# A change to a kernel

A Trainium2 kernel in raw Bass. Each change is traced through the code before it is run; then its result is given, and at the end why.

## The inputs

From the reference program:

~~~python
kernel_name = 'mk_macaron_d1_jaxref_r8_6e96cd'
~~~

The reference program's inputs, by name, type and shape:

~~~text
L0_attn_x: float32 [4, 1024, 256]
L0_attn_WQ: float32 [2048, 256]
L0_attn_bQ: float32 [2048]
L0_attn_WK: float32 [512, 256]
L0_attn_bK: float32 [512]
L0_attn_WV: float32 [512, 256]
L0_attn_bV: float32 [512]
L0_attn_proj: float32 [2048, 256]
L0_ffn_w_gate_router: float32 [8, 256]
L0_ffn_w_gate_proj: float32 [8, 96, 256]
L0_ffn_w_up_proj: float32 [8, 96, 256]
L0_ffn_w_down_proj: float32 [8, 256, 96]
~~~

## The kernel

This version passes the check below. Parts that the changes do not touch are left out, as marked.

~~~python
from contextlib import ExitStack
import numpy as np
import concourse.bass as bass
from concourse import mybir
F32 = mybir.dt.float32
F32R = mybir.dt.float32r
BF16 = mybir.dt.bfloat16
U32 = mybir.dt.uint32
ALU = mybir.AluOpType
ACT = mybir.ActivationFunctionType
AX = mybir.AxisListType
P = 128
B, T, D = 4, 1024, 256
KD = D // P
TILES = B * T // P
E, FE = 8, 96
F = E * FE
FB = F // P
CT = 4
# ... lines 20 to 23 left out
QT = T // P
EPS = 1e-5
MASKED = -3.0e38
def need(eng, sem, value):
    if isinstance(value, int) and value <= 0:
        return
    eng.wait_ge(sem, value)
class Chain:
    def __init__(self, nc, eng, sem, base, spare):
        self.nc, self.eng, self.sem, self.base, self.spare, self.n = nc, eng, sem, base, spare, 0
    def link(self, ins):
        self.n += 1
        ins.then_inc(self.sem, 1)
    def settle(self):
        self.eng.wait_ge(self.sem, self.base + self.n)
    def settle_first(self):
        self.settle()
        self.nc.vector.memset(self.spare, 0.0)
def split_terms(hi_a, lo_a, hi_b, lo_b):
    return [(hi_a, hi_b), (hi_a, lo_b), (lo_a, hi_b)]
def as_f32(ap):
    return ap.bitcast(F32)
def prep_buffers(sb):
    return {
        "stats": sb("stats", [P, CT, 6]), "mv": sb("mv", [P, CT, 2]), "veps": sb("veps", [P, CT]),
        "rstd": sb("rstd", [P, CT]), "xn": sb("xn", [P, CT, D]),
        "xt_hi": sb("xt_hi", [P, 2, KD, CN], F32R), "xt_lo": sb("xt_lo", [P, 2, KD, CN], F32R),
        "lg_t": sb("lg_t", [2 * E, CN]), "lg": sb("lg", [P, CT, E]),
        "top": sb("top", [P, CT, 8]), "top_i": sb("top_i", [P, CT, 8], U32), "top_f": sb("top_f", [P, CT, 2]),
        "gap": sb("gap", [P, CT]), "th": sb("th", [P, CT]), "spare": sb("spare", [P, 1]),
        "prob": sb("prob", [P, CT, 2]), "one1": sb("one1", [P, CT, E]), "one2": sb("one2", [P, CT, E]),
        "wtok": sb("wtok", [P, CT, E]), "wsp": sb("wsp", [P, CT, 2, E], F32R),
# ... lines 56 to 70 stand in the diff
    def rstd_of(self, pool, c):
        nc, buf = self.nc, self.buf
        pool.wait_ge(self.stats_done, c + 1)
        nc.gpsimd.tensor_tensor(buf["veps"][:, :], buf["mv"][:, :, 1], self.consts["eps"][:, :],
                                ALU.add).then_inc(self.pstep, 1)
# ... lines 76 to 90 stand in the diff
    def statistics(self, dve, c):
        nc, buf = self.nc, self.buf
        if self.x_in is not None:
            dve.wait_ge(self.x_in, 16 * (c + 1))
        chain = Chain(nc, dve, self.statstep, CT * c, buf["spare"][:, :])
        for k in range(CT):
            chain.link(nc.vector.bn_stats(buf["stats"][:, k, :], self.x[:, c * CT + k, :]))
        chain.settle_first()
        for k in range(CT):
            last = nc.vector.bn_aggr(buf["mv"][:, k, :], buf["stats"][:, k, :])
        last.then_inc(self.stats_done, 1)
    def normalise(self, dve, c):
        buf = self.buf
        dve.wait_ge(self.rstd_done, c + 1)
        need(dve, self.xt_made, KD * c)
        for k in range(CT):
            last = self.nc.vector.tensor_scalar(buf["xn"][:, k, :], self.x[:, c * CT + k, :], buf["mv"][:, k, 0:1],
                                                buf["rstd"][:, k:k + 1], ALU.subtract, ALU.mult)
        last.then_inc(self.xn_done, 1)
    def xt_low(self, dve, c, par, k, bank):
        dve.wait_ge(self.xt_hi_done, KD * c + k + 1)
        self.nc.vector.tensor_tensor(self.buf["xt_lo"][:, par, k, :], bank, as_f32(self.buf["xt_hi"][:, par, k, :]),
                                     ALU.subtract).then_inc(self.xt_lo_done, 1)
    def top_two(self, dve, c, bank):
        nc, buf = self.nc, self.buf
        lg, top, top_i = buf["lg"], buf["top"], buf["top_i"]
        chain = Chain(nc, dve, self.vstep, self.VSTEPS * c, buf["spare"][:, :])
        dve.wait_ge(self.lg_tok_made, c + 1)
        chain.link(nc.vector.tensor_copy(lg[:, :, :], bank[:, 0:CT * E].rearrange("p (k e) -> p k e", e=E)))
        chain.settle_first()
        for k in range(CT):
            chain.link(nc.vector.max(top[:, k, :], lg[:, k, :]))
        chain.settle()
        nc.vector.tensor_tensor(buf["gap"][:, :], top[:, :, 0], top[:, :, 1], ALU.subtract).then_inc(self.gap_done, 1)
        for k in range(CT):
            last = nc.vector.max_index(top_i[:, k, :], top[:, k, :], lg[:, k, :])
        chain.link(last)
        chain.settle()
        chain.link(nc.vector.tensor_copy(buf["top_f"][:, :, :], top_i[:, :, 0:2]))
        chain.settle()
        i8 = self.consts["iota"][:, :].rearrange("p (k e) -> p k e", e=E)
# ... lines 132 to 158 stand in the diff
            pe.wait_ge(self.xt_lo_done, KD * c + k)
        self.transpose(c, k, bank)
    def transpose(self, c, k, bank):
        for t in range(CT):
            last = self.nc.tensor.transpose(bank[:, t * P:(t + 1) * P], self.buf["xn"][:, t, k * P:(k + 1) * P],
                                            self.consts["ident"][:, :])
        last.then_inc(self.xt_made, 1)
    def logits(self, pe, c, par, bank):
        pe.wait_ge(self.xt_lo_done, KD * (c + 1))
        terms = [(k, self.buf[xt]) for xt in ("xt_hi", "xt_lo") for k in range(KD)]
        for i, (k, xt) in enumerate(terms):
            last = self.nc.tensor.matmul(bank[0:2 * E, :], self.w["rt"][:, k, :], xt[:, par, k, :],
                                         start=i == 0, stop=i == len(terms) - 1)
        last.then_inc(self.lg_made, 1)
    def logits_by_token(self, pe, c, bank):
        pe.wait_ge(self.lg_t_done, c + 1)
        for t in range(CT):
            last = self.nc.tensor.matmul(bank[:, t * E:(t + 1) * E], self.buf["lg_t"][:, t * P:(t + 1) * P],
                                         self.consts["pair"][:, :], start=True, stop=True)
        last.then_inc(self.lg_tok_made, 1)
    def weights_by_feature(self, pe, c, bank):
        pe.wait_ge(self.wsp_done, c + 1)
        for t in range(CT):
            last = self.nc.tensor.transpose(bank[0:2 * E, t * P:(t + 1) * P],
                                            as_f32(self.buf["wsp"][:, t, :, :]).rearrange("p a e -> p (a e)"),
                                            self.consts["ident"][:, :])
        last.then_inc(self.wt_made, 1)
def moe_phase(nc, name, x, consts, w, banks, prep, load=None, store=None, fold=None, after=None):
    put_off = fold is None
    ident, sel, pair, iota = consts["ident"], consts["sel"], consts["pair"], consts["iota"]
    with ExitStack() as ctx:
        def sb(n, shape, dt=F32):
            return ctx.enter_context(nc.sbuf_tensor(f"{name}_{n}", shape, dt))
        def sem(n):
            return ctx.enter_context(nc.semaphore(f"{name}_{n}"))
        xt_hi, xt_lo, wt = prep.buf["xt_hi"], prep.buf["xt_lo"], prep.buf["wt"]
# ... lines 195 to 201 left out
        wb_ps, dn_ps, misc_ps = banks["q"][0][:, :], [banks["q"][1], banks["q"][2]], banks["q"][3][:, :]
# ... lines 203 to 207 left out
        if load is not None:
            raw_gu = sb("raw_gu", [P, KD, 2 * F])
            raw_dn = sb("raw_dn", [P, FB, D])
            raw_rt = sb("raw_rt", [P, KD, E])
            raw_sel = sb("raw_sel", [2 * E, FB, P], BF16)
# ... lines 213 to 219 left out
            parts = [(rt_in, raw_rt[:, :, :], w["rt"][:, :, 0:E], w["rt"][:, :, E:2 * E])]
# ... lines 221 to 226 left out
        if load is not None or store is not None:
            @block.sync
            def _(sp):
                if load is not None:
# ... lines 231 to 235 left out
                    for n in ("ident_b", "mask_b"):
                        sp.dma_start(consts[n][:, :], load[n]).then_inc(att_in, 16)
# ... lines 238 to 247 left out
                    for t, n in stores:
                        sp.wait_ge(dn_free, t + n + 2)
                        sp.dma_start(store["out"][:, t:t + n, :], x[:, t:t + n, :]).then_inc(store["sem"], 16)
                    sp.wait_ge(store["sem"], 16 * len(stores))
        @block.gpsimd
        def _(pool):
            if load is not None:
                nc.gpsimd.memset(consts["eps"][:, :], EPS).then_inc(prep.consts_set, 1)
                nc.gpsimd.memset(consts["mhalf"][:, :], -0.5).then_inc(prep.consts_set, 1)
# ... lines 257 to 264 stand in the diff
                    flat = total.rearrange("p g d -> p (g d)")
                    pool.wait_ge(rep_in[i], 16 * (R - 1))
                    for r in range(R - 1):
                        nc.gpsimd.tensor_tensor(flat, flat, repeats[r], ALU.add).then_inc(folded, 1)
                        pool.wait_ge(folded, i * (R - 1) + r + 1)
                bq = load["attn"]["bq"][0]
                for r in range(1, R):
                    nc.gpsimd.tensor_tensor(bq[:, 0, :], bq[:, 0, :], bq[:, r, :], ALU.add).then_inc(folded, 1)
                    pool.wait_ge(folded, 2 * (R - 1) + r)
                after.rstd_of(pool, 0)
        @block.scalar
        def _(act):
            if load is not None:
# ... lines 278 to 286 left out
                def weight_high(n):
                    arrived, raw, high, _ = parts[n]
                    act.wait_ge(arrived, 16)
                    nc.scalar.activation(high, raw, ACT.Copy).then_inc(whigh, 1)
            def silu(c, fb):
                n = c * FB + fb
                act.wait_ge(gate_made, n + 1)
                need(act, gu_done, n - 1)
                nc.scalar.activation(sg[:, fb % 2, :], gate_ps[fb % 2], ACT.Silu).then_inc(silu_done, 1)
            def hi(c, par, fb):
                act.wait_ge(hid_done, c * FB + fb + 1)
                nc.scalar.activation(h_hi[:, par, fb, :], hid[:, fb % 2, :], ACT.Copy).then_inc(hi_done, 1)
            def chunk(c, par, last, first=False):
                if load is None or not first:
                    silu(c, 0)
                    if first:
                        prep.xt_high(act, c + 1, 1 - par, 0, misc_ps)
                    silu(c, 1)
                    hi(c, par, 0)
                    if first:
                        prep.xt_high(act, c + 1, 1 - par, 1, misc_ps)
                    hi(c, par, 1)
                if not last and not first:
                    prep.xt_high(act, c + 1, 1 - par, 0, misc_ps)
                    prep.xt_high(act, c + 1, 1 - par, 1, misc_ps)
                silu(c, 2)
                if not last:
                    prep.logits_out(act, c + 1, misc_ps)
                hi(c, par, 2)
                silu(c, 3)
# ... lines 317 to 323 stand in the diff
                    prep.weights_out(act, c + 1, 1 - par, misc_ps)
                hi(c, par, 5)
            if load is not None:
                for n in range(UP_READY):
                    weight_high(n)
                prep.xt_high(act, 0, 0, 0, misc_ps)
                prep.xt_high(act, 0, 0, 1, banks["q"][0][:, :])
                prep.logits_out(act, 0, misc_ps)
# ... lines 332 to 338 stand in the diff
                hi(0, 0, 0)
                prep.xt_high(act, 1, 1, 1, misc_ps)
                hi(0, 0, 1)
                weight_high(UP_READY)
            chunk(0, 0, False, first=True)
            with act.Fori(0, (CHUNKS - 2) // 2) as j:
                chunk(2 * j + 1, 1, False)
                chunk(2 * j + 2, 0, False)
            chunk(CHUNKS - 1, 1, True)
# ... lines 348 to 350 left out
        def _(dve):
            if load is not None:
                def weight_low(n):
                    _, raw, high, low_part = parts[n]
                    dve.wait_ge(whigh, n + 1)
                    nc.vector.tensor_tensor(low_part, raw, as_f32(high), ALU.subtract).then_inc(wlow, 1)
            def gate_up(c, fb):
# ... lines 358 to 360 left out
                nc.vector.tensor_tensor(gu[:, fb % 2, :], sg[:, fb % 2, :], up_ps[fb % 2], ALU.mult).then_inc(gu_done, 1)
            def weigh(c, fb):
# ... lines 363 to 365 left out
                nc.vector.tensor_tensor(hid[:, fb % 2, :], gu[:, fb % 2, :], wb_ps, ALU.mult).then_inc(hid_done, 1)
            def low(c, par, fb):
                n = c * FB + fb
                dve.wait_ge(hi_done, n + 1)
                nc.vector.tensor_tensor(h_lo[:, par, fb, :], hid[:, fb % 2, :], as_f32(h_hi[:, par, fb, :]),
                                        ALU.subtract).then_inc(lo_done, 1)
            def residual(c, k):
                dve.wait_ge(dn_made, CT * c + k + 1)
                nc.vector.tensor_tensor(x[:, c * CT + k, :], dn_ps[k % 2][:, 0:D], x[:, c * CT + k, :],
                                        ALU.add).then_inc(dn_free, 1)
            def chunk(c, par, first, last):
                opened = first and load is not None
                if not last and not first:
# ... lines 379 to 381 left out
                if not first:
                    low(c - 1, 1 - par, FB - 1)
                weigh(c, 0)
                if first:
                    prep.xt_low(dve, c + 1, 1 - par, 0, misc_ps)
                elif not last:
                    prep.normalise(dve, c + 1)
                gate_up(c, 1)
                low(c, par, 0)
                weigh(c, 1)
                if first:
                    prep.xt_low(dve, c + 1, 1 - par, 1, misc_ps)
                low(c, par, 1)
                if opened:
                    weight_low(UP_READY)
# ... lines 397 to 404 stand in the diff
                low(c, par, 2)
                weigh(c, 3)
                if not last:
                    prep.top_two(dve, c + 1, misc_ps)
# ... lines 409 to 416 stand in the diff
            nc.vector.memset(prep.buf["spare"][:, :], 0.0).then_inc(dn_free, 2)
            if load is not None:
                prep.statistics(dve, 0)
                for n in range(GATE_READY - 1):
                    weight_low(n)
                prep.normalise(dve, 0)
                weight_low(GATE_READY - 1)
                prep.xt_low(dve, 0, 0, 0, misc_ps)
                prep.xt_low(dve, 0, 0, 1, banks["q"][0][:, :])
                for n in range(GATE_READY, UP_READY):
                    weight_low(n)
                prep.statistics(dve, 1)
# ... lines 429 to 435 stand in the diff
                chunk(2 * j + 1, 1, False, False)
                chunk(2 * j + 2, 0, False, False)
            chunk(CHUNKS - 1, 1, False, True)
            low(CHUNKS - 1, 1, FB - 1)
            if fold is not None:
                after.statistics(dve, 0)
                after.normalise(dve, 0)
                fold.dve(dve)
            else:
# ... lines 445 to 449 left out
        def _(pe):
# ... lines 451 to 456 left out
            def gate(c, par, fb):
                need(pe, silu_done, c * FB + fb - 1)
                product(gate_ps[fb % 2], slice(fb * P, (fb + 1) * P), par).then_inc(gate_made, 1)
            def up(c, par, fb):
                need(pe, gu_done, c * FB + fb - 1)
                product(up_ps[fb % 2], slice(F + fb * P, F + (fb + 1) * P), par).then_inc(up_made, 1)
            def weight(c, par, fb):
                need(pe, hid_done, c * FB + fb)
# ... lines 465 to 482 left out
            def chunk(c, par, first, last):
                if not (first and load is not None):
                    hidden(c, par, 0)
                if first:
                    prep.transposes(pe, c + 1, 0, misc_ps)
                if not (first and load is not None):
                    hidden(c, par, 1)
                else:
                    weight(c, par, 1)
                if first:
                    prep.transposes(pe, c + 1, 1, misc_ps)
# ... lines 494 to 501 stand in the diff
                hidden(c, par, 3)
                if not last:
                    prep.logits_by_token(pe, c + 1, misc_ps)
                hidden(c, par, 4)
                hidden(c, par, 5)
                if not last:
                    prep.weights_by_feature(pe, c + 1, misc_ps)
            if load is not None:
                pe.wait_ge(id_in, 16)
                prep.transposes(pe, 0, 0, misc_ps)
                prep.transposes(pe, 0, 1, banks["q"][0][:, :])
                pe.wait_ge(wlow, GATE_READY)
                prep.logits(pe, 0, 0, misc_ps)
                gate(0, 0, 0)
                pe.wait_ge(small_in, 16 * 3)
                prep.logits_by_token(pe, 0, misc_ps)
# ... lines 518 to 521 left out
                prep.weights_by_feature(pe, 0, misc_ps)
# ... lines 523 to 529 left out
            if fold is not None:
# ... lines 531 to 534 left out
                pe.wait_ge(after.xn_done, 1)
# ... lines 536 to 542 left out
class Fold:
# ... lines 544 to 552 left out
    def pe(self, pe, used):
# ... lines 554 to 572 left out
        group(s1[:, 0:D], [(bv[:, g:g + 1].broadcast_to([P, P]), proj[:, g, :]) for g in gs])
        group(s1[:, D:D + 1], [(bq[:, 0, g:g + 1].broadcast_to([P, P]), bk[:, g:g + 1]) for g in gs]).then_inc(self.made, 1)
    def act(self, act):
        q3 = self.banks["q"][3][:, :].rearrange("p (m n) -> p m n", m=KD)
        s0 = self.banks["s"][0][:, :].rearrange("p (m n) -> p m n", m=KD)
        copy = self.nc.scalar.activation
        act.wait_ge(self.made, 1)
        copy(self.a_hi[:, :, :], q3, ACT.Copy).then_inc(self.high, 1)
        act.wait_ge(self.made, 2)
        copy(self.b_f[:, :, 0:D], s0[:, :, 0:D], ACT.Copy, scale=HS ** -0.5).then_inc(self.high, 1)
        copy(self.b_f[:, :, D:D + 1], s0[:, :, D:D + 1], ACT.Copy).then_inc(self.high, 1)
        act.wait_ge(self.high, 3)
        act.wait_ge(self.pad, 1)
        copy(self.b_hi[:, :, :], self.b_f[:, :, :], ACT.Copy).then_inc(self.high, 1)
    def dve(self, dve):
# ... lines 588 to 592 left out
        vector.tensor_tensor(self.a_lo[:, :, :], q3, as_f32(self.a_hi[:, :, :]), ALU.subtract)
        dve.wait_ge(self.made, 3)
        vector.tensor_copy(self.y_bias[:, :], s1[:, D + 1:D + 1 + KD])
        vector.tensor_scalar(self.v_bias[:, 0:D], s1[:, 0:D], HS ** -0.5, None, ALU.mult)
        vector.tensor_copy(self.v_bias[:, D:D + 1], s1[:, D:D + 1])
        dve.wait_ge(self.high, 4)
        vector.tensor_tensor(self.b_lo[:, :, :], self.b_f[:, :, :], as_f32(self.b_hi[:, :, :]), ALU.subtract)
def first_transposes_banks(banks):
    return [banks["q"][0][:, :], banks["s"][1][:, CN:]]
def attention_phase(nc, x, consts, fold, banks, first, prep):
    ident = consts["ident"]
    STEPS = B * QT
    AHEAD = CT
    VW = fold.VW
    RING = (QT + AHEAD) // CT
    VR = QT + 2
    a_hi, a_lo, b_hi, b_lo, y_bias, v_bias = fold.a_hi, fold.a_lo, fold.b_hi, fold.b_lo, fold.y_bias, fold.v_bias
    groups = [(i + CT) // CT for i in range(QT)]
    GROUPS = sum(groups)
    def group0(g):
        return g // QT * GROUPS + sum(groups[:g % QT])
    def place(t):
        return t // CT % RING, slice(t % CT * P, (t % CT + 1) * P)
    with ExitStack() as ctx:
        def sb(n, shape, dt=F32):
            return ctx.enter_context(nc.sbuf_tensor(f"att_{n}", shape, dt))
# ... lines 619 to 625 stand in the diff
        v_f = sb("v_f", [P, 2, D])
        v_hi, v_lo = sb("v_hi", [P, VR, D], F32R), sb("v_lo", [P, VR, D], F32R)
        shift = sb("shift", [P, STEPS])
        neg_max, bias = sb("neg_max", [P, 2]), sb("bias", [P, 2])
        prob = sb("prob", [P, 2, T])
        total, inv = sb("total", [P, 2]), sb("inv", [P, 2])
        pt_hi, pt_lo = sb("pt_hi", [P, QT, P], F32R), sb("pt_lo", [P, QT, P], F32R)
        first.buf = {**first.buf, "xt_hi": xt_hi, "xt_lo": xt_lo}
        s_ps, pt_ps = banks["s"], banks["q"][0:2]
# ... lines 635 to 637 left out
            return s_ps[(g + 1) % 2][:, CN:]
        def other_pt(g):
            return groups[(g - 1) % QT] == 1
        def t_ps(t):
            g = t - AHEAD
            bank = before_ps(g) if g % 2 == 0 else pt_ps[group0(g) % 2] if other_pt(g) else v_ps
            return bank[:, 0:D]
        def y_ps(p, m):
            return before_ps(2 * p - 1)[:, m * 2 * P:(m + 1) * 2 * P]
# ... lines 647 to 653 stand in the diff
        v_made, shift_done, v_f_done, v_hi_done, v_done = (sem(n) for n in ("v_made", "shift_done", "v_f_done", "v_hi_done", "v_done"))
# ... lines 655 to 686 stand in the diff
                four, cols = place(t)
                act.wait_ge(t_made, t - CT + 1)
                nc.scalar.activation(xt_hi[:, four, :, cols], t_ps(t).rearrange("p (k c) -> p k c", k=KD),
                                     ACT.Copy).then_inc(xt_hi_done, 1)
            def y_high(p):
                act.wait_ge(y_made, p + 1)
                for m in range(KD):
                    last = nc.scalar.activation(yt_hi[:, p % 2, m, :], y_ps(p, m), ACT.Identity,
                                                bias=y_bias[:, m:m + 1])
                last.then_inc(y_hi_done, 1)
            def v_high(t):
                act.wait_ge(v_f_done, t + 1)
                nc.scalar.activation(v_hi[:, t % VR, :], v_f[:, t % 2, :], ACT.Copy).then_inc(v_hi_done, 1)
            def exps(g):
                n = (g % QT + 1) * P
                act.wait_ge(bias_done, g + 1)
                need(act, inv_done, g - 1)
                nc.scalar.activation(prob[:, g % 2, 0:n], s_ps[g % 2][:, 0:n], ACT.Exp, bias=bias[:, g % 2:g % 2 + 1],
                                     accum_out=total[:, g % 2:g % 2 + 1]).then_inc(exp_done, 1)
            def pt_high(g, r):
                k = min(CT, g % QT + 1 - r * CT)
                G = group0(g) + r
                act.wait_ge(pt_made, G + 1)
                nc.scalar.activation(pt_hi[:, r * CT:r * CT + k, :].rearrange("p k c -> p (k c)"),
                                     pt_ps[G % 2][:, 0:k * P], ACT.Copy).then_inc(pt_hi_done, 1)
            for k in range(KD):
                first.xt_high(act, 0, 0, k, first_banks[k])
# ... lines 714 to 733 stand in the diff
                        prep.xt_high(act, 0, 0, k, prep_banks[k])
                if g < STEPS:
                    exps(g)
            prep.weights_out(act, 0, 0, prep_bank)
        @block.vector
# ... lines 739 to 748 stand in the diff
                nc.vector.tensor_tensor(xt_lo[:, four, :, cols], t_ps(t).rearrange("p (k c) -> p k c", k=KD),
                                        as_f32(xt_hi[:, four, :, cols]), ALU.subtract).then_inc(xt_lo_done, 1)
            def y_low(p):
                dve.wait_ge(y_hi_done, p + 1)
                for m in range(KD):
                    last = nc.vector.scalar_tensor_tensor(yt_lo[:, p % 2, m, :], y_ps(p, m),
                                                          y_bias[:, m:m + 1], as_f32(yt_hi[:, p % 2, m, :]),
                                                          ALU.add, ALU.subtract)
                last.then_inc(y_lo_done, 1)
            def v_value(t):
                dve.wait_ge(v_made, t + 1)
                need(dve, v_done, t - 1)
                nc.vector.tensor_tensor(shift[:, t:t + 1], v_ps[:, D:D + 1], v_bias[:, D:D + 1],
                                        ALU.add).then_inc(shift_done, 1)
                nc.vector.tensor_tensor(v_f[:, t % 2, :], v_ps[:, 0:D], v_bias[:, 0:D], ALU.add).then_inc(v_f_done, 1)
            def maximum(g):
                i = g % QT
# ... lines 766 to 768 left out
            def exp_bias(g):
# ... lines 770 to 772 left out
                nc.vector.tensor_scalar(bias[:, g % 2:g % 2 + 1], neg_max[:, g % 2:g % 2 + 1], c, c,
                                        ALU.subtract, ALU.add).then_inc(bias_done, 1)
            def pt_low(g, r):
                k = min(CT, g % QT + 1 - r * CT)
# ... lines 777 to 779 left out
                nc.vector.tensor_tensor(pt_lo[:, blocks, :].rearrange("p k c -> p (k c)"), pt_ps[G % 2][:, 0:k * P],
                                        as_f32(pt_hi[:, blocks, :]).rearrange("p k c -> p (k c)"),
                                        ALU.subtract).then_inc(pt_lo_done, 1)
            def inverse(g):
                dve.wait_ge(exp_done, g + 1)
                nc.vector.reciprocal(inv[:, g % 2:g % 2 + 1], total[:, g % 2:g % 2 + 1]).then_inc(inv_done, 1)
            def residual(g):
                dve.wait_ge(pv_made, g + 1)
                dve.wait_ge(inv_done, g + 1)
                nc.vector.scalar_tensor_tensor(x[:, g, :], pv_ps, inv[:, g % 2:g % 2 + 1], x[:, g, :],
                                               ALU.mult, ALU.add).then_inc(x_done, 1)
            for k in range(KD):
                first.xt_low(dve, 0, 0, k, first_banks[k])
# ... lines 793 to 801 stand in the diff
                if g + AHEAD + 1 < STEPS:
                    statistics(g + AHEAD + 1)
                if g == STEPS - CT:
                    prep.statistics(dve, 0)
                if g == STEPS - CT + 1:
                    prep.normalise(dve, 0)
                if g == STEPS - 2:
# ... lines 809 to 824 stand in the diff
                        prep.xt_low(dve, 0, 0, k, prep_banks[k])
# ... lines 826 to 831 stand in the diff
                    prep.normalise(dve, 1)
                if g > 0:
                    residual(g - 1)
        @block.tensor
        def _(pe):
            def group(out, pairs):
                for n, (a, b) in enumerate(pairs):
                    last = nc.tensor.matmul(out, a, b, start=n == 0, stop=n == len(pairs) - 1)
                return last
            def transposes(t):
                n, g = t - CT, t - AHEAD
                if g % 2 and other_pt(g):
                    need(pe, pt_lo_done, group0(g) - 1)
# ... lines 845 to 851 stand in the diff
                last.then_inc(t_made, 1)
            def y(p):
                need(pe, exp_done, 2 * p - 1)
                need(pe, xt_lo_done, 2 * p + 2 - CT)
                four, _ = place(2 * p)
                cols = slice(2 * p % CT * P, (2 * p % CT + 2) * P)
                for m in range(KD):
                    pairs = [(a[:, k, m * P:(m + 1) * P], t[:, four, k, cols])
                             for a, t in split_terms(a_hi, a_lo, xt_hi, xt_lo) for k in range(KD)]
                    last = group(y_ps(p, m), pairs)
                last.then_inc(y_made, 1)
            def v(t):
                four, cols = place(t)
                need(pe, v_f_done, t)
                need(pe, xt_lo_done, min((t - 1) // 2 * 2, STEPS - CT))
# ... lines 867 to 869 left out
            def scores(g):
                i = g % QT
                need(pe, exp_done, g - 1)
                pe.wait_ge(y_lo_done, g // 2 + 1)
                need(pe, xt_lo_done, min(g, STEPS - CT))
# ... lines 875 to 884 left out
                last = nc.tensor.matmul(s_ps[g % 2][:, n - P:n], consts["ident_b"][:, :], consts["mask_b"][:, :],
                                        start=False, stop=True, skip_group_check=True)
                last.then_inc(s_made, 1)
            def prob_transposes(g):
                i = g % QT
                pe.wait_ge(exp_done, g + 1)
                need(pe, xt_lo_done, min(g + 1, STEPS - CT))
                for r in range(groups[i]):
                    G = group0(g) + r
                    need(pe, pt_lo_done, G - 1)
                    for k in range(r * CT, min(i + 1, (r + 1) * CT)):
                        last = nc.tensor.transpose(pt_ps[G % 2][:, (k - r * CT) * P:(k - r * CT + 1) * P],
                                                   prob[:, g % 2, k * P:(k + 1) * P], ident[:, :])
                    last.then_inc(pt_made, 1)
            def values(g):
                i = g % QT
                need(pe, x_done, g)
# ... lines 902 to 906 left out
                    for m, (p, w) in enumerate(split_terms(pt_hi, pt_lo, v_hi, v_lo)):
                        last = nc.tensor.matmul(pv_ps, p[:, k, :], w[:, slot, :], start=k + m == 0,
                                                stop=k == i and m == 2)
                last.then_inc(pv_made, 1)
            pe.wait_ge(first.xt_lo_done, KD)
            v(0)
            y(0)
            for g in range(STEPS):
                if g == STEPS - 1:
# ... lines 916 to 930 stand in the diff
                    for k in range(KD):
                        prep.transpose(0, k, prep_banks[k])
                scores(g)
                if g > 0:
                    values(g - 1)
            prob_transposes(STEPS - 1)
            prep.weights_by_feature(pe, 0, prep_bank)
            values(STEPS - 1)
def build(nc, a, out):
    with ExitStack() as ctx:
        def sb(n, shape, dt=F32):
            return ctx.enter_context(nc.sbuf_tensor(n, shape, dt))
        x = sb("x", [P, TILES, D])
        consts = {
            "ident": sb("ident", [P, P]),
            "sel": sb("sel", [2 * E, FB, P], F32R),
            "pair": sb("pair", [2 * E, E]),
            "iota": sb("iota", [P, CT * E]),
            "mhalf": sb("mhalf", [P, CT]),
# ... lines 950 to 952 left out
        w = {
            "gu_hi": sb("gu_hi", [P, KD, 2 * F], F32R), "gu_lo": sb("gu_lo", [P, KD, 2 * F], F32R),
            "dn_hi": sb("dn_hi", [P, FB, D], F32R), "dn_lo": sb("dn_lo", [P, FB, D], F32R),
            "rt": sb("rt", [P, KD, 2 * E], F32R),
# ... lines 957 to 984 left out
        def sem(n):
            return ctx.enter_context(nc.semaphore(n))
        buf = prep_buffers(sb)
        fold = Fold(nc, aw, banks, sb, sem)
        moe1_prep, first, moe2_prep = (Prep(nc, x, consts, w, buf, lambda s, n=n: sem(f"{n}_{s}"), x_in)
                                       for n, x_in in (("prep1", sem("x_in")), ("first", None), ("prep2", None)))
        moe_phase(nc, "moe1", x, consts, w, banks, moe1_prep, load=load, fold=fold, after=first)
        attention_phase(nc, x, consts, fold, banks, first, moe2_prep)
        out_t = out.rearrange("b (n p) d -> p (b n) d", p=P)
        moe_phase(nc, "moe2", x, consts, w, banks, moe2_prep, store={"out": out_t, "sem": sem("stored")})
def kernel(**inputs):
# ... lines 996 to 1000 left out
    sel = (experts[None, :] == (np.arange(2 * E) % E)[:, None]).astype(np.float32)
    arrays = {
# ... lines 1003 to 1012 left out
        "sel": sel.reshape(2 * E, FB, P).astype(bf16),
        "pair": np.tile(np.eye(E, dtype=np.float32), (2, 1)),
        "iota": np.tile(np.arange(E, dtype=np.float32), (P, CT)),
# ... lines 1016 to 1027 left out
~~~

## The check

Each version is built for the chip and then run in the instruction-level simulator with its race detector on. The run must end, and the outputs must be finite and agree with the reference within bounds. A version can fail by a data race, a semaphore race, a deadlock, NaN or inf, wrong values, a read of memory that it has not written, or a refusal by the build. The simulator fills memory that was never written with NaN and refuses most reads of bytes that still belong to an earlier tile.

## Change 1, to the kernel above

~~~diff
--- before.py
+++ after.py
@@ -56,15 +56,15 @@
         "wt": sb("wt", [2 * E, 2, CN], F32R),
     }
 class Prep:
-    VSTEPS = 12
-    TOP_VSTEPS = 8
+    VSTEPS = 7
     def __init__(self, nc, x, consts, w, buf, sem, x_in=None):
         self.nc, self.x, self.consts, self.w, self.x_in = nc, x, consts, w, x_in
         self.buf = buf
         self.stats_done, self.rstd_done, self.xn_done = sem("stats_done"), sem("rstd_done"), sem("xn_done")
         self.xt_made, self.xt_hi_done, self.xt_lo_done = sem("xt_made"), sem("xt_hi_done"), sem("xt_lo_done")
         self.lg_made, self.lg_t_done, self.lg_tok_made = sem("lg_made"), sem("lg_t_done"), sem("lg_tok_made")
-        self.gap_done, self.th_done, self.wsp_done = sem("gap_done"), sem("th_done"), sem("wsp_done")
+        self.gap_done, self.th_done, self.prob_done = sem("gap_done"), sem("th_done"), sem("prob_done")
+        self.one_done, self.wstep, self.wsp_done = sem("one_done"), sem("wstep"), sem("wsp_done")
         self.wt_made, self.wt_done = sem("wt_made"), sem("wt_done")
         self.consts_set = sem("consts_set")
         self.statstep, self.vstep, self.pstep = sem("statstep"), sem("vstep"), sem("pstep")
@@ -76,15 +76,32 @@
         pool.wait_ge(self.pstep, c + 1)
         nc.gpsimd.tensor_tensor(buf["rstd"][:, :], buf["veps"][:, :], self.consts["mhalf"][:, :],
                                 ALU.pow).then_inc(self.rstd_done, 1)
+    def token_weights(self, pool, c):
+        tt, buf = self.nc.gpsimd.tensor_tensor, self.buf
+        prob, one1, one2, wtok, wsp = (buf[n] for n in ("prob", "one1", "one2", "wtok", "wsp"))
+        steps = 4
+        pool.wait_ge(self.one_done, c + 1)
+        pool.wait_ge(self.prob_done, c + 1)
+        tt(one1[:, :, :], one1[:, :, :], prob[:, :, 0:1].broadcast_to([P, CT, E]), ALU.mult).then_inc(self.wstep, 1)
+        tt(one2[:, :, :], one2[:, :, :], prob[:, :, 1:2].broadcast_to([P, CT, E]), ALU.mult).then_inc(self.wstep, 1)
+        pool.wait_ge(self.wstep, steps * c + 2)
+        tt(wtok[:, :, :], one1[:, :, :], one2[:, :, :], ALU.add).then_inc(self.wstep, 1)
+        tt(wsp[:, :, 0, :], one1[:, :, :], one2[:, :, :], ALU.add).then_inc(self.wstep, 1)
+        pool.wait_ge(self.wstep, steps * (c + 1))
+        tt(wsp[:, :, 1, :], wtok[:, :, :], as_f32(wsp[:, :, 0, :]), ALU.subtract).then_inc(self.wsp_done, 1)
     def xt_high(self, act, c, par, k, bank):
         act.wait_ge(self.xt_made, KD * c + k + 1)
         self.nc.scalar.activation(self.buf["xt_hi"][:, par, k, :], bank, ACT.Copy).then_inc(self.xt_hi_done, 1)
     def logits_out(self, act, c, bank):
         act.wait_ge(self.lg_made, c + 1)
         self.nc.scalar.activation(self.buf["lg_t"][:, :], bank[0:2 * E, :], ACT.Copy).then_inc(self.lg_t_done, 1)
-    def tanh(self, act, c):
+    def pair_weights(self, act, c):
+        buf, copy = self.buf, self.nc.scalar.activation
         act.wait_ge(self.gap_done, c + 1)
-        self.nc.scalar.activation(self.buf["th"][:, :], self.buf["gap"][:, :], ACT.Tanh, scale=0.5).then_inc(self.th_done, 1)
+        copy(buf["th"][:, :], buf["gap"][:, :], ACT.Tanh, scale=0.5).then_inc(self.th_done, 1)
+        act.wait_ge(self.th_done, c + 1)
+        copy(buf["prob"][:, :, 0], buf["th"][:, :], ACT.Copy, bias=0.25, scale=0.25)
+        copy(buf["prob"][:, :, 1], buf["th"][:, :], ACT.Copy, bias=0.25, scale=-0.25).then_inc(self.prob_done, 1)
     def weights_out(self, act, c, par, bank):
         act.wait_ge(self.wt_made, c + 1)
         self.nc.scalar.activation(self.buf["wt"][:, par, :], bank[0:2 * E, :], ACT.Copy).then_inc(self.wt_done, 1)
@@ -132,27 +149,8 @@
         for r in range(2):
             last = nc.vector.tensor_tensor(buf[f"one{r + 1}"][:, :, :], i8,
                                            buf["top_f"][:, :, r:r + 1].broadcast_to([P, CT, E]), ALU.is_equal)
-        chain.link(last)
-        assert chain.n == self.TOP_VSTEPS
-    def token_weights(self, dve, c):
-        nc, buf = self.nc, self.buf
-        prob, one1, one2, wtok, wsp = (buf[n] for n in ("prob", "one1", "one2", "wtok", "wsp"))
-        chain = Chain(nc, dve, self.vstep, self.VSTEPS * c + self.TOP_VSTEPS, buf["spare"][:, :])
-        dve.wait_ge(self.th_done, c + 1)
-        nc.vector.tensor_scalar(prob[:, :, 0], buf["th"][:, :], 0.25, 0.25, ALU.mult, ALU.add)
-        chain.link(nc.vector.tensor_scalar(prob[:, :, 1], buf["th"][:, :], -0.25, 0.25, ALU.mult, ALU.add))
-        chain.settle()
-        nc.vector.tensor_tensor(one1[:, :, :], one1[:, :, :], prob[:, :, 0:1].broadcast_to([P, CT, E]), ALU.mult)
-        chain.link(nc.vector.tensor_tensor(one2[:, :, :], one2[:, :, :],
-                                           prob[:, :, 1:2].broadcast_to([P, CT, E]), ALU.mult))
-        chain.settle()
-        chain.link(nc.vector.tensor_tensor(wtok[:, :, :], one1[:, :, :], one2[:, :, :], ALU.add))
-        chain.settle()
-        chain.link(nc.vector.tensor_copy(wsp[:, :, 0, :], wtok[:, :, :]))
-        chain.settle()
-        assert self.TOP_VSTEPS + chain.n == self.VSTEPS
-        nc.vector.tensor_tensor(wsp[:, :, 1, :], wtok[:, :, :], as_f32(wsp[:, :, 0, :]),
-                                ALU.subtract).then_inc(self.wsp_done, 1)
+        last.then_inc(self.one_done, 1)
+        assert chain.n == self.VSTEPS
     def transposes(self, pe, c, k, bank):
         pe.wait_ge(self.xn_done, c + 1)
         if k > 0:
@@ -257,8 +255,11 @@
                 pool.wait_ge(prep.consts_set, 2)
                 prep.rstd_of(pool, 0)
                 prep.rstd_of(pool, 1)
+                prep.token_weights(pool, 0)
+            prep.token_weights(pool, 1)
             with pool.Fori(2, CHUNKS) as c:
                 prep.rstd_of(pool, c)
+                prep.token_weights(pool, c)
             if load is not None:
                 pool.wait_ge(att_in, 16 * 9)
                 for i, total in enumerate((load["attn"]["wq"][0], load["attn"]["proj"][0])):
@@ -317,7 +318,7 @@
                 hi(c, par, 3)
                 silu(c, 4)
                 if not last:
-                    prep.tanh(act, c + 1)
+                    prep.pair_weights(act, c + 1)
                 hi(c, par, 4)
                 silu(c, 5)
                 if not last:
@@ -332,7 +333,7 @@
                 silu(0, 0)
                 act.wait_ge(small_in, 16 * 3)
                 nc.scalar.activation(sel[:, :, :], raw_sel[:, :, :], ACT.Copy).then_inc(sel_done, 1)
-                prep.tanh(act, 0)
+                prep.pair_weights(act, 0)
                 silu(0, 1)
                 prep.weights_out(act, 0, 0, misc_ps)
                 prep.xt_high(act, 1, 1, 0, misc_ps)
@@ -397,8 +398,8 @@
                 for k in range(CT):
                     if not first and not (put_off and last and k >= CT - KD):
                         residual(c - 1, k)
-                    if not last and not first and k < KD:
-                        prep.xt_low(dve, c + 1, 1 - par, k, misc_ps)
+                    if not last and not first and k % (CT // KD) == 0:
+                        prep.xt_low(dve, c + 1, 1 - par, k // (CT // KD), misc_ps)
                 gate_up(c, 2)
                 weigh(c, 2)
                 gate_up(c, 3)
@@ -409,8 +410,6 @@
                 gate_up(c, 4)
                 low(c, par, 3)
                 weigh(c, 4)
-                if not last:
-                    prep.token_weights(dve, c + 1)
                 gate_up(c, 5)
                 low(c, par, 4)
                 weigh(c, 5)
@@ -429,7 +428,6 @@
                 dve.wait_ge(small_in, 16 * 3)
                 prep.top_two(dve, 0, misc_ps)
                 gate_up(0, 0)
-                prep.token_weights(dve, 0)
                 prep.normalise(dve, 1)
             chunk(0, 0, True, False)
             with dve.Fori(0, (CHUNKS - 2) // 2) as j:
@@ -494,8 +492,8 @@
                 for t in range(CT):
                     if not first and not (put_off and last and t >= CT - KD):
                         down(c - 1, 1 - par, t)
-                    if not last and not first and t < KD:
-                        prep.transposes(pe, c + 1, t, misc_ps)
+                    if not last and not first and t % (CT // KD) == 0:
+                        prep.transposes(pe, c + 1, t // (CT // KD), misc_ps)
                 hidden(c, par, 2)
                 if not last:
                     prep.logits(pe, c + 1, 1 - par, misc_ps)
@@ -619,7 +617,7 @@
         def sem(n):
             return ctx.enter_context(nc.semaphore(f"att_{n}"))
         stats, mv = sb("stats", [P, 2, 6]), sb("mv", [P, 2, 2])
-        veps, rstd = sb("veps", [P, 1]), sb("rstd", [P, 1])
+        veps, rstd = sb("veps", [P, 1]), sb("rstd", [P, 2])
         xn = sb("xn", [P, 2, D])
         xt_hi, xt_lo = sb("xt_hi", [P, RING, KD, CN], F32R), sb("xt_lo", [P, RING, KD, CN], F32R)
         yt_hi, yt_lo = sb("yt_hi", [P, 2, KD, 2 * P], F32R), sb("yt_lo", [P, 2, KD, 2 * P], F32R)
@@ -647,7 +645,7 @@
         first_banks = first_transposes_banks(banks)
         prep_bank = v_ps[:, :]
         prep_banks = [prep_bank, before_ps(STEPS - 2)]
-        stats_made, stats_done, xn_done = sem("stats_made"), sem("stats_done"), sem("xn_done")
+        stats_made, stats_done, rstd_done, xn_done = (sem(n) for n in ("stats_made", "stats_done", "rstd_done", "xn_done"))
         pstep = sem("pstep")
         t_made, xt_hi_done, xt_lo_done = sem("t_made"), sem("xt_hi_done"), sem("xt_lo_done")
         y_made, y_hi_done, y_lo_done = sem("y_made"), sem("y_hi_done"), sem("y_lo_done")
@@ -655,32 +653,33 @@
         s_made, max_done, bias_done, exp_done = sem("s_made"), sem("max_done"), sem("bias_done"), sem("exp_done")
         pt_made, pt_hi_done, pt_lo_done = sem("pt_made"), sem("pt_hi_done"), sem("pt_lo_done")
         inv_done, pv_made, x_done = sem("inv_done"), sem("pv_made"), sem("x_done")
+        def early(g):
+            return 0 < g % QT < CT
         block = ctx.enter_context(nc.Block())
         @block.gpsimd
         def _(pool):
-            def normalise(t):
+            def rstd_of(t):
                 n = t - CT
                 pool.wait_ge(stats_done, n + 1)
                 nc.gpsimd.tensor_tensor(veps[:, :], mv[:, n % 2, 1:2], consts["eps"][:, 0:1], ALU.add).then_inc(pstep, 1)
-                pool.wait_ge(pstep, 2 * n + 1)
-                nc.gpsimd.tensor_tensor(rstd[:, :], veps[:, :], consts["mhalf"][:, 0:1], ALU.pow).then_inc(pstep, 1)
-                pool.wait_ge(pstep, 2 * n + 2)
-                need(pool, t_made, n - 1)
-                nc.gpsimd.tensor_scalar(xn[:, n % 2, :], x[:, t, :], mv[:, n % 2, 0:1], rstd[:, :],
-                                        ALU.subtract, ALU.mult).then_inc(xn_done, 1)
+                pool.wait_ge(pstep, n + 1)
+                need(pool, xn_done, n - 1)
+                nc.gpsimd.tensor_tensor(rstd[:, n % 2:n % 2 + 1], veps[:, :], consts["mhalf"][:, 0:1],
+                                        ALU.pow).then_inc(rstd_done, 1)
             def v_low(t):
                 pool.wait_ge(v_hi_done, t + 1)
                 nc.gpsimd.tensor_tensor(v_lo[:, t % VR, :], v_f[:, t % 2, :], as_f32(v_hi[:, t % VR, :]),
                                         ALU.subtract).then_inc(v_done, 1)
-            normalise(CT)
+            rstd_of(CT)
             v_low(0)
             for g in range(STEPS - 1):
                 v_low(g + 1)
                 if g + AHEAD + 1 < STEPS:
-                    normalise(g + AHEAD + 1)
+                    rstd_of(g + AHEAD + 1)
                 if g == STEPS - CT:
                     prep.rstd_of(pool, 0)
             prep.rstd_of(pool, 1)
+            prep.token_weights(pool, 0)
         @block.scalar
         def _(act):
             def xt_high(t):
@@ -714,20 +713,21 @@
             v_high(0)
             y_high(0)
             for g in range(STEPS + 1):
-                if g == STEPS - 1:
-                    prep.logits_out(act, 0, prep_bank)
+                if early(g):
+                    v_high(g + 1)
+                    if g + AHEAD < STEPS:
+                        xt_high(g + AHEAD)
                 if g > 0:
                     for r in range(groups[(g - 1) % QT]):
                         pt_high(g - 1, r)
-                if g + 1 < STEPS:
-                    v_high(g + 1)
-                if g == STEPS - 1:
-                    prep.tanh(act, 0)
-                if g + AHEAD < STEPS and g % 2 and other_pt(g):
-                    xt_high(g + AHEAD)
+                if not early(g):
+                    if g + 1 < STEPS:
+                        v_high(g + 1)
+                    if g == STEPS - 1:
+                        prep.pair_weights(act, 0)
                 if g % 2 and g + 1 < STEPS:
                     y_high((g + 1) // 2)
-                if g + AHEAD < STEPS and not (g % 2 and other_pt(g)):
+                if not early(g) and g + AHEAD < STEPS:
                     xt_high(g + AHEAD)
                 if g == STEPS - 2:
                     for k in range(KD):
@@ -739,10 +739,16 @@
         def _(dve):
             def statistics(t):
                 n = t - CT
-                need(dve, xn_done, n - 1)
+                need(dve, rstd_done, n - 1)
                 nc.vector.bn_stats(stats[:, n % 2, :], x[:, t, :]).then_inc(stats_made, 1)
                 dve.wait_ge(stats_made, n + 1)
                 nc.vector.bn_aggr(mv[:, n % 2, :], stats[:, n % 2, :]).then_inc(stats_done, 1)
+            def normalise(t):
+                n = t - CT
+                dve.wait_ge(rstd_done, n + 1)
+                need(dve, t_made, n - 1)
+                nc.vector.tensor_scalar(xn[:, n % 2, :], x[:, t, :], mv[:, n % 2, 0:1], rstd[:, n % 2:n % 2 + 1],
+                                        ALU.subtract, ALU.mult).then_inc(xn_done, 1)
             def xt_low(t):
                 four, cols = place(t)
                 dve.wait_ge(xt_hi_done, t - CT + 1)
@@ -793,9 +799,12 @@
             statistics(CT)
             v_value(0)
             y_low(0)
+            normalise(CT)
             for g in range(STEPS + 1):
                 if g + 1 < STEPS:
                     v_value(g + 1)
+                if early(g) and g + AHEAD < STEPS:
+                    xt_low(g + AHEAD)
                 if g > 0:
                     for r in range(groups[(g - 1) % QT]):
                         pt_low(g - 1, r)
@@ -809,16 +818,13 @@
                     prep.statistics(dve, 1)
                 if g == STEPS - 1:
                     prep.top_two(dve, 0, prep_bank)
-                    prep.token_weights(dve, 0)
-                short = g % QT < CT
-                if g % 2 and other_pt(g) and g + AHEAD < STEPS:
-                    xt_low(g + AHEAD)
-                if short and g < STEPS:
+                short = g % QT < CT and g < STEPS
+                if short:
                     maximum(g)
                     exp_bias(g)
                 if g % 2 and g + 1 < STEPS:
                     y_low((g + 1) // 2)
-                if not (g % 2 and other_pt(g)) and g + AHEAD < STEPS:
+                if not early(g) and g + AHEAD < STEPS:
                     xt_low(g + AHEAD)
                 if g == STEPS - 2:
                     for k in range(KD):
@@ -826,6 +832,8 @@
                 if not short and g < STEPS:
                     maximum(g)
                     exp_bias(g)
+                if g + AHEAD + 1 < STEPS:
+                    normalise(g + AHEAD + 1)
                 if g > 0:
                     inverse(g - 1)
                 if g == STEPS:
@@ -845,7 +853,7 @@
                 elif g % 2:
                     pe.wait_ge(v_f_done, g + 2)
                 else:
-                    need(pe, exp_done, g)
+                    need(pe, exp_done, g - early(g))
                 pe.wait_ge(xn_done, n + 1)
                 for k in range(KD):
                     last = nc.tensor.transpose(t_ps(t)[:, k * P:(k + 1) * P], xn[:, n % 2, k * P:(k + 1) * P], ident[:, :])
@@ -916,15 +924,13 @@
                     prep.logits(pe, 0, 0, prep_bank)
                 if g + 1 < STEPS:
                     v(g + 1)
+                if early(g) and g + AHEAD < STEPS:
+                    transposes(g + AHEAD)
                 if g > 0:
                     prob_transposes(g - 1)
-                if g == STEPS - 1:
-                    prep.logits_by_token(pe, 0, prep_bank)
-                if g % 2 and other_pt(g) and g + AHEAD < STEPS:
-                    transposes(g + AHEAD)
                 if g % 2 and g + 1 < STEPS:
                     y((g + 1) // 2)
-                if not (g % 2 and other_pt(g)) and g + AHEAD < STEPS:
+                if not early(g) and g + AHEAD < STEPS:
                     transposes(g + AHEAD)
                 if g == STEPS - 2:
                     pe.wait_ge(v_f_done, STEPS)
~~~

### Trace

1. The hunks in order.
- Prep constants: `VSTEPS` goes 12 to 7, and `TOP_VSTEPS` goes. New semaphores are `prob_done`, `one_done`, `wstep`.
- `token_weights` moves from VectorE to GpSimd. `tanh` becomes `pair_weights` on ScalarE, which also writes `prob`.
- `top_two` ends with `one_done`.
- The moe pool block gains `token_weights` for 0, 1 and the loop. ScalarE calls are renamed, and VectorE calls of `token_weights` go.
- In the moe chunk, `transposes` and `xt_low` move from trips 0, 1 to trips 0, 2.
- Attention: `rstd` widens to `[P, 2]`, `rstd_done` is new, and `normalise` moves from GpSimd to VectorE.
- Attention order: `early(g)` reorders `xt_high`, `xt_low`, `v_high` and `transposes`; the exp wait becomes `g - early(g)`.
- Attention end: ScalarE loses its `logits_out` lines, and TensorE loses its `logits_by_token` lines.

2. Is `VSTEPS = 7` right? `top_two` links one `tensor_copy` (1), four `max` (5), one `max_index` (6) and the `top_f` copy (7). The two `is_equal` now signal `one_done` instead. The chain base for chunk c is 7c, so the assert and the waits agree.

3. Are GpSimd's `wstep` counts right? Each call adds 1 for `one1`, 1 for `one2`, 1 for `wtok` and 1 for `wsp[:, :, 0, :]`, which is four. For c = 0 the waits are 2 and 4, for c = 1 they are 6 and 8, and for c = 7 they are 30 and 32. The last subtract signals `wsp_done` instead. Every read of an earlier product has a full count before it, as the Trainium skill's GPSIMD Engine Reference asks where one instruction reads another's result. All operands are SBUF, so the ban on PSUM for this engine is not touched.

4. Who writes `prob` before GpSimd reads it? `pair_weights` writes `th`, waits `th_done` at c + 1, writes 0.25·th + 0.25 and 0.25 − 0.25·th, and the second raises `prob_done`. ScalarE's queue is strict FIFO, and `token_weights` waits on both `one_done` and `prob_done`. The values equal the old `tensor_scalar` pair.

5. Does the moe pool order block anything? moe1 runs rstd 0, rstd 1, weights 0, weights 1, then rstd c and weights c for 2 to 7. VectorE runs `top_two(1)` in chunk 0 before `normalise(2)` in chunk 1, so the order agrees. For prep2, rstd 0, rstd 1 and weights 0 belong to attention, and weights 1 opens moe2. No cycle is visible there, although the place of some statistics calls is left out.

6. Do the chunk trips match? With CT = 4 and KD = 2, both engines test `t % 2 == 0` and pass k = 0 at trip 0 and k = 1 at trip 2. TensorE's second transpose waits `xt_lo_done >= 2c' + 1`, which VectorE's trip 0 supplies after `residual(c - 1, 0)`, fed by the preceding `down`. It closes.

7. Attention statistics: `rstd_of` for n waits `stats_done >= n + 1`, then `pstep >= n + 1`, then `xn_done >= n - 1`, so `rstd` slot n % 2 is free of `normalise` n − 2. VectorE's `statistics` waits `rstd_done >= n - 1`, so GpSimd has read `mv` from n − 2. `normalise` waits `rstd_done >= n + 1` and `t_made >= n - 1`. At g, n = g + 1 for statistics, rstd and normalise alike, so production precedes use.

8. Does the earlier transpose collide? At g = 2, t = 6 goes to `s_ps[1][:, CN:]`. `exps(1)` reads only 256 columns of `s_ps[1]`, and at g − 1 ≤ 2 modulo 8 at most 384, so with CN equal to 512 columns (CT * P, taken from its uses) the upper bank is not being read. The weakened exp wait is covered. At g = 1 the target is `pt_ps[1]`, free at the start, and `prob_transposes(1)` later waits `xt_lo_done >= 2`. At g = 3, `group0(3)` is 3, so the target is `pt_ps[1]`, last holding G = 1, and the wait is `pt_lo_done >= 2`. It closes. At g = 5, `early` is false and the `v_ps` path stays as it was.

9. End of attention, with B = 4, QT = 8 and STEPS = 32. At g = 31, VectorE runs `prep.top_two(dve, 0, prep_bank)`, whose first wait is `dve.wait_ge(self.lg_tok_made, c + 1)`, that is 1. Who raises prep2's `lg_tok_made`? Only `logits_by_token`. The TensorE loop at g = 31 now prints `prep.logits(pe, 0, 0, prep_bank)`, then `prob_transposes(30)`, `y` and `transposes` guards that are false, `scores(31)` and `values(30)`. After the loop come `prob_transposes(31)`, `prep.weights_by_feature(pe, 0, prep_bank)` and `values(31)`. The old `prep.logits_by_token(pe, 0, prep_bank)` has no replacement.

10. Could another place supply it? prep1 and prep2 have separately named semaphores. In moe2, `logits_by_token` is called with c + 1, at least 1, and the c = 0 call sits under `load is not None`, false for moe2. It also comes after this block. On ScalarE, the printed g = 31 trip has `pair_weights` but no `logits_out`, so `lg_t_done` and `lg_t` lack a producer as well.

11. Consequence: VectorE stops at `lg_tok_made >= 1` with the count at 0, and never issues the work of `top_two`. `gap_done` stays 0, so ScalarE stops in `pair_weights` before `exps(31)`. GpSimd waits on `one_done`. TensorE's `prob_transposes(31)` waits `exp_done >= 32` and never gets it. All four stand on every schedule.

12. Weighing: the counts, slots and banks of the printed moved work close, and no earlier race follows from them. The missing producer is certain whatever the timing, and nothing reads stale data past it because the wait holds. The forecast is a hang at the last attention step.

Verdict before the run: it deadlocks (chance of passing: 3 in 100).

### Result

The version deadlocked.

~~~text
DeadlockException: Deadlock detected!
simulate(): machine quiescent with 20 timeline(s) still parked — deadlock:
  core 0 I-2239: parked on SemWait { wait: SyncWait { sync_type: semaphore, id: 158, ant_name: Some("prep2_one_done"), wait_mode: sem_ge_imm, wait_value: Some(1), wait_reg: None }, receive_overhead_ns: 8 }
  core 0 I-2609: parked on SemWait { wait: SyncWait { sync_type: semaphore, id: 155, ant_name: Some("prep2_gap_done"), wait_mode: sem_ge_imm, wait_value: Some(1), wait_reg: None }, receive_overhead_ns: 8 }
  core 0 I-3477: parked on SemWait { wait: SyncWait { sync_type: semaphore, id: 154, ant_name: Some("prep2_lg_tok_made"), wait_mode: sem_ge_imm, wait_value: Some(1), wait_reg: None }, receive_overhead_ns: 7 }
[cut]
~~~

## Trying a fix

Steps 9 to 11 found it: I-3477 is VectorE at `prep2_lg_tok_made` >= 1, I-2609 ScalarE at `prep2_gap_done`, I-2239 GpSimd at `prep2_one_done`; the list is cut. Both deleted producers, `logits_by_token` and `logits_out`, must return in trip `STEPS - 1`, in their former order.

~~~diff
--- before.py
+++ after.py
@@ -714,4 +714,6 @@
             y_high(0)
             for g in range(STEPS + 1):
+                if g == STEPS - 1:
+                    prep.logits_out(act, 0, prep_bank)
                 if early(g):
                     v_high(g + 1)
@@ -929,4 +931,6 @@
                 if g > 0:
                     prob_transposes(g - 1)
+                if g == STEPS - 1:
+                    prep.logits_by_token(pe, 0, prep_bank)
                 if g % 2 and g + 1 < STEPS:
                     y((g + 1) // 2)
~~~

`prep.logits` feeds `logits_out`, whose `lg_t_done` releases `logits_by_token`; `lg_tok_made` then reaches 1 and `top_two` supplies `gap_done` and `one_done`. TensorE issues `prob_transposes(30)` before its new wait, so `pt_high(30)` and `pt_low(30)` can finish. The remaining risk is a fault hidden in moe2 or in the reordered attention slots, since the run never got past the last attention trip. The printed counts there close, so passing is likely. Chance of passing: 88 in 100.

The patched version passed the check.

The pass confirms that the two restored calls cure the deadlock, and moe2 now runs to the end with agreeing outputs; the patched version was not run on a chip. Only the two deletions are taken back, at their former places in the trip, so no other overlap or move of the change is given up. The two hunks ran together, but the code shows that both are needed: without `logits_by_token` nothing raises `lg_tok_made` to 1, and without `logits_out` the restored `logits_by_token` would itself wait on `lg_t_done` for ever.

## Why change 1 failed

The rule comes from the code: a wait for at least 1 cannot end when no reachable instruction raises its semaphore. Before the change, `lg_t_done` and `lg_tok_made` each had a producer in that trip, `logits_out` on ScalarE and `logits_by_token` on TensorE. The kernel would be expected to hang on a chip too (not run): the Trainium skill's page on debugging hangs names unsatisfiable semaphore waits as a usual cause.

The trace in hindsight. The forecast before the run was right. Steps 9 and 10 decided it, by asking who raises prep2's `lg_tok_made`, and both hold; step 11 derived the waits that the message prints.

Recounted: 1 + 4 + 1 + 1 = 7 links; `wstep` waits of 30 and 32 at c = 7; `group0(3)` = 3, so `pt_ps[1]` with a wait for 2; n = g + 1; `exp_done` 32.

Step 3 cites the GPSIMD page too broadly: the page asks for the wait where an instruction reads partitions that a different core wrote; the counts hold all the same.

Step 5 left the statistics calls to omitted lines and said so. Step 8 took CN as 512 from its uses. The pass of the patched version, which differs only by the two restored calls, settles in the simulator, for the check's inputs, the doubts about the moved GpSimd work, the chunk trips and the earlier transposes. It says nothing of the chip.

To carry over. When a change moves or removes calls, match every removed call to an added one. For each that has none, check whether a wait on a semaphore that it raised still stands, and whether another reachable instruction brings the count up to that wait.
